# A change to a kernel

A Trainium2 kernel in raw Bass. Each change is traced through the code before it is run; then its result is given, and at the end why.

## The inputs

From the reference program:

~~~python
kernel_name = 'mk_flamingo_gated_d1_seqx_r4_b667d5'
~~~

The reference program's inputs, by name, type and shape:

~~~text
x: float32 [4, 512, 256]
ctx_1024: float32 [4, 1601, 256]
itok_BxS_0_511: int32 [4, 512]
g_xattn: float32 [1]
g_ffn: float32 [1]
L0_xattn_Wq: float32 [256, 256]
L0_xattn_Wkv: float32 [512, 256]
L0_xattn_Wo: float32 [256, 256]
L0_ffn_gate_w: float32 [8, 256]
L0_ffn_w1: float32 [8, 256, 1024]
L0_ffn_b1: float32 [8, 1024]
L0_ffn_w2: float32 [8, 1024, 256]
L0_ffn_b2: float32 [8, 256]
~~~

## The kernel

This version passes the check below. Parts that the changes do not touch are left out, as marked.

~~~python
import itertools
from contextlib import ExitStack, nullcontext
import concourse.bass as bass
from concourse import mybir
P = 128
F32 = mybir.dt.float32
F16 = mybir.dt.float16
BF16 = mybir.dt.bfloat16
I32 = mybir.dt.int32
U8 = mybir.dt.uint8
U32 = mybir.dt.uint32
ALU = mybir.AluOpType
# ... lines 13 to 19 left out
def flamingo_layer(nc, x, ctx_in, seg, g_xattn, g_ffn, Wq, Wkv, Wo, gate_w, w1, b1, w2, b2, out):
    B, S, D = x.shape
    CTX = ctx_in.shape[1]
    E, _, F = w1.shape
# ... lines 24 to 28 left out
    HALF = P // 2
    N_FULL = (B * S * TOP_K + E * (HALF - 1)) // P
    SURE = (B * S * TOP_K - E * HALF) // P
    PAIRS = E // 2
    NL = N_FULL + PAIRS
    JOBS = []
    for f in range(N_FULL):
        JOBS.append((False, f))
        if f % 6 == 0 and 0 < f < SURE:
            JOBS.append((True, f // 6 - 1))
    NT, ALWAYS = len(JOBS), SURE + PAIRS
    EVEN = [SURE // E + (r < SURE % E) for r in range(E)]
    FIRST_AT = [sum(EVEN[0:r]) for r in range(E)]
    assert NT == NL and JOBS.index((True, PAIRS - 1)) == ALWAYS - 4 and JOBS[ALWAYS] == (False, SURE)
    N_TOK = B * S
# ... lines 44 to 51 left out
    XD = D + E
    xd = nc.dram_tensor("tokens_split", (N_TOK, XD), F32).ap()
# ... lines 54 to 61 left out
    xd_v = xd.rearrange("(t p) d -> t p d", p=P)
    xd_comb = xd.rearrange("(t p) d -> p t d", p=P)[:, :, D:XD]
    out_rows = out.rearrange("b s d -> (b s) d")
    out_v = out_rows.rearrange("(t p) d -> t p d", p=P)
    with ExitStack() as ctx:
# ... lines 67 to 205 left out
        slot_odd = sb("slot_odd", [HALF, PAIRS], I32)
        slot_row = over(1740, NL).bitcast(I32)
# ... lines 208 to 212 left out
        xg = [sel0[:, XD * i:XD * i + XD] for i in range(4)]
        xg16 = [g[:, 0:D].bitcast(F16) for g in xg]
        xT = [sel0_16[:, 2176 + 512 * i:2688 + 512 * i].rearrange("p (a c) -> p a c", a=4) for i in range(2)]
        y_sb = [sel3[:, 256 * i:256 * i + 256] for i in range(4)]
# ... lines 217 to 247 left out
        names = """unused x_in0 x_in1 x_in2 x_in3 seg_in wkv_in ctx_in0 ctx_in1 wraw_in small_in w_in0 w_in1 consts cast_consts
# ... lines 249 to 256 left out
            rt shifts_ok rt_exp comb_ok rt_ps row_ps row_ok pad_hot_ok pad_ps pad_ok span_ps span_ok from_ps from_ok prev_ok tables list_ps tile_ps tile_ok prev_ps comb_in
            half_tables rows_ps
            slot_w_ok gathered0 gathered1 gathered2 gathered3 xT_ps xT_ok xT_in0 xT_in1 h_ps silu_ok hhi_ok hlo_ok y_half y_ps y_low_ok y_sum_ok y_ok scattered out_done""".split()
        s = {n: sem(n) for n in names}
        block = ctx.enter_context(nc.Block(no_gpsimd_drain=True))
        def wait(eng, name, value):
            if not isinstance(value, int) or value > 0:
                eng.wait_ge(s[name], value)
# ... lines 265 to 273 left out
        def expert_steps(step, lead, lag):
            for q in range(-lead, NT + lag):
                step(q, q % 4, lambda d: 0 <= q + d < NT)
# ... lines 277 to 288 left out
        def is_pair(q):
            return JOBS[q][0]
        def list_column(q):
            pair, n = JOBS[q]
            return N_FULL + n if pair else n
        def weight_column(q, i):
            return list_column(q) + i * PAIRS
        def scatters_ahead(q):
            return q + sum(pair for pair, _ in JOBS[0:max(q, 0)])
        def rows_of_half(i):
            return slice(HALF * i, HALF * i + HALF)
        def tile_count(eng):
            return eng.value_load(tiles_i[0:1, 0:1], min_val=SURE, max_val=N_FULL)
        def filled(eng, tiles, q):
            return eng.If(tiles > JOBS[q][1]) if q >= ALWAYS else nullcontext()
        def expert_at(eng, q):
            n = JOBS[q][1]
            return eng.value_load(tile_e[0:1, n:n + 1], min_val=0, max_val=E - 1)
        def expert_in_pair(eng, q, i):
            rank = 2 * JOBS[q][1] + i
# ... lines 309 to 314 left out
        def at(v):
            return slice(v, v + 1) if isinstance(v, int) else bass.ds(v, 1)
        def spread_mid(ap, n):
            return ap.rearrange("p (o c) -> p o c", o=1).to_broadcast([P, n, ap.shape[1]])
        def place(v):
            return w_parts[:, at(v), :, :].rearrange("p u a c -> p (u a c)").bitcast(F32)
        def part(v, a):
            return w_parts[:, at(v), a, :].rearrange("p u c -> p (u c)")
# ... lines 323 to 332 left out
        def weights_in(eng, t):
            e, k = t // 2, t % 2
            rows = (w1_rows, w2_rows)[k]
# ... lines 336 to 338 left out
            eng.dma_start(dst, rows[e * n:e * n + n, :].rearrange("(k p) n -> p k n", p=P)).then_inc(s[f"w_in{k}"], 16)
        @block.sync
        def _(sp):
# ... lines 342 to 350 left out
            def chunk(n, done, src, dst):
                sp.dma_start(ctx_g, ctx_rows[bass.ds(src, P), :]).then_inc(s["g_ctx"], 16)
                sp.wait_ge(s["g_kv"], n + 1)
                sp.dma_start(kv_all[bass.ds(dst, P), :], kv_g).then_inc(s["g_stored"], 16)
                wait(sp, "g_stored", done * 16 + 16)
                sp.sem_inc(s["unused"], 1)
            general = flag(sp)
            with sp.If(general > 0):
                with sp.Fori(0, B) as b:
# ... lines 360 to 363 left out
                    for i in range(WIN - 1):
                        sp.dma_start(kv_all[bass.ds(b * CTX_ROWS + (CTX + i), 1), :], kv_g[P - 1:P, :])\
                            .then_inc(s["g_stored"], 16)
                    wait(sp, "g_stored", b * (16 * (CHUNKS + WIN)) + 16 * (CHUNKS + WIN))
# ... lines 368 to 402 left out
            sp.wait_ge(s["rt"], RT_LIST)
            tiles = tile_count(sp)
            def tokens_turned(q):
                with filled(sp, tiles, q):
                    sp.wait_ge(s[f"gathered{q % 4}"], 16 * (q // 4 + 1))
                    wait(sp, "h_ps", q * 2 - 2)
# ... lines 409 to 415 left out
            wait(sp, "scattered", tiles * 16 + E * 16)
            sp.sem_inc(s["unused"], 1)
        @block.gpsimd
        def _(pool):
# ... lines 420 to 438 left out
            def first_norms(n, some):
                pool.wait_ge(s["aggr1"], some.stop)
                pool.tensor_scalar(rstd1[:, some], mv1[:, some, 1], EPS, None, ALU.add).then_inc(s["var1"], 1)
# ... lines 442 to 447 left out
            first_norms(1, slice(0, TPB))
# ... lines 449 to 457 left out
            def norms(u, n):
                some, i = slice(u % 4, u % 4 + n), norm_call(u)
                wait(pool, "x2_ok", u + n - 4)
                if u < LATE:
                    pool.wait_ge(s["squared"], u + n)
                    pool.tensor_scalar(var2[:, 0:n], mv2[:, some, 1], X_SCALE ** -2 / D ** 3, X_SCALE ** -2 * EPS,
                                       ALU.mult, ALU.add).then_inc(s["var2_ok"], 1)
                else:
                    pool.wait_ge(s["aggr2"], u + n - LATE)
                    pool.tensor_scalar(var2[:, 0:n], mv2[:, some, 1], EPS, X_SCALE ** -2, ALU.add, ALU.mult)\
                        .then_inc(s["var2_ok"], 1)
                pool.wait_ge(s["var2_ok"], i + 1)
                pool.tensor_tensor(rstd2[:, some], var2[:, 0:n], half[:, 0:n], ALU.pow).then_inc(s["rstd2_ok"], 1)
                if u == T - 1:
                    return
                pool.wait_ge(s["rstd2_ok"], i + 1)
                for c in range(some.start, some.stop):
                    last = pool.tensor_scalar(shift2[:, c:c + 1], mv2[:, c:c + 1, 0], rstd2[:, c:c + 1],
                                              -1.0 / D if u < LATE else -1.0, ALU.mult, ALU.mult)
                last.then_inc(s["shift2_ok"], 1)
            def gather(first, last):
                with pool.If(general < 1):
                    for u in range(first, last):
                        if u % TPB == 0:
                            pool.wait_ge(s[f"kv_out{u // TPB}"], 16)
                        wait(pool, "aT_ps", u - SLOTS + 1)
                        pool.indirect_dma_start(slot(u).rearrange("p j c -> p (j c)"), None, kv_near[u // TPB],
                                                bass.IndirectOffsetOnAxis(win_near[:, u:u + 1], 0))\
                            .then_inc(s[f"sel_in{u % SLOTS}"], 16)
                with pool.Else():
                    for u in range(first, last):
                        wait(pool, "aT_ps", u - SLOTS + 1)
                        pool.indirect_dma_start(slot(u).rearrange("p j c -> p (j c)"), None, kv_all,
                                                bass.IndirectOffsetOnAxis(win_all[:, u:u + 1], 0))\
                            .then_inc(s[f"sel_in{u % SLOTS}"], 16)
            def remainder(u):
                pool.wait_ge(s["x2hi_ok"], u + 1)
                pool.tensor_tensor(split_at(u)[:, D:2 * D], x2[:, u % 2, :], split_at(u)[:, 0:D], ALU.subtract)\
                    .then_inc(s["xsplit_ok"], 1)
            def shifts(some, found):
                pool.wait_ge(s["rt"], found)
                first = r_m8[:, some, 0:1].to_broadcast([P, some.stop - some.start, E])
                pool.tensor_tensor(r_tmp[:, some, :], logit[:, some, :], first, ALU.subtract).then_inc(s["shifts_ok"], 1)
            gather(0, TPB)
            first_norms(2, slice(TPB, T))
            for t in range(T - 1):
                if t >= 1:
                    values(t - 1)
                if t >= 4 and t % 2 == 0:
                    norms(t - 4, 2)
                if 0 < t < 3:
                    gather(t + 3, t + 4)
                elif t == 3:
                    gather(6, 8)
                elif 3 < t < T - 4:
                    gather(t + 4, t + 5)
                if 4 <= t < T - 2:
                    remainder(t - 4)
            values(T - 2)
            remainder(T - 6)
            norms(T - 4, 1)
            remainder(T - 5)
            norms(T - 3, 1)
            remainder(T - 4)
            norms(T - 2, 1)
            remainder(T - 3)
            shifts(slice(0, SEEN), RT_SEEN)
            norms(T - 1, 1)
            remainder(T - 2)
            remainder(T - 1)
            shifts(slice(SEEN, T), RT_TOP)
            pool.wait_ge(s["rt_exp"], 2)
            pool.wait_ge(s["rt"], RT_CUM)
            late = slice(SEEN, T)
            pool.tensor_scalar(r_p[:, late, :], r_ex[:, late, :], gate2[:, 0:1], None, ALU.mult).then_inc(s["comb_ok"], 1)
            pool.wait_ge(s["comb_ok"], 1)
            pool.tensor_tensor(r_p[:, late, :], r_p[:, late, :], r_m16[:, late, :], ALU.mult).then_inc(s["comb_ok"], 1)
            pool.wait_ge(s["rt"], RT_INVERSE)
            pool.wait_ge(s["comb_ok"], 2)
            pool.tensor_tensor(r_comb[:, late, :], r_p[:, late, :], inverse(late), ALU.mult).then_inc(s["comb_ok"], 1)
            for n in range(3):
                pool.wait_ge(s[f"xd_out{n}"], 16 * ((T - n + 2) // 3))
# ... lines 540 to 551 stand in the diff
                            turned(pool, q + 1)
                            for i in range(2):
                                product = pool.tensor_tensor(slot_w[:, at(weight_column(q + 1, i))],
                                                             xg[(k + 1) % 4][:, bass.ds(e[i] + D, 1)],
                                                             valid[:, at(column)], ALU.mult)
                            product.then_inc(s["slot_w_ok"], 1)
                        else:
                            e = expert_at(pool, q + 1)
# ... lines 560 to 592 stand in the diff
            act.dma_start(ctx0[:, 0, :], ctx_first[:, 0, :]).then_inc(s["ctx_in0"], 16)
            act.dma_start(xs[:, 0:TPB, :], x_v[:, 0:TPB, :]).then_inc(s["x_in0"], 16)
            act.dma_start(xs[:, TPB:2 * TPB, :], x_v[:, TPB:2 * TPB, :]).then_inc(s["x_in1"], 16)
            act.dma_start(gates[:, 0:1], g_xattn.rearrange("(o n) -> o n", o=1).to_broadcast([P, 1]))\
                .then_inc(s["small_in"], 16)
            act.dma_start(gates[:, 1:2], g_ffn.rearrange("(o n) -> o n", o=1).to_broadcast([P, 1]))\
                .then_inc(s["small_in"], 16)
            act.dma_start(b1_raw, b1.rearrange("e (c p) -> (e c) p", p=P)).then_inc(s["small_in"], 16)
            act.dma_start(b2_raw, b2.rearrange("e (c p) -> (e c) p", p=P)).then_inc(s["small_in"], 16)
            act.dma_start(gate_raw, gate_w).then_inc(s["small_in"], 16)
            act.wait_ge(s["ctxT_ps"], 1)
            act.activation(ctxT[:, 0, :, :].rearrange("p k c -> p (k c)"), ps[:, 0, 0:256], ACT.Copy)\
                .then_inc(s["ctxT_ok"], 1)
            act.wait_ge(s["wkvT_ps"], 1)
            act.activation(WkvT[:, 0, :], ps[:, 2, :], ACT.Copy).then_inc(s["wkvT_ok0"], 1)
            general = flag(act)
            def chunk(n):
                act.wait_ge(s["g_ctxT_ps"], n + 1)
                act.activation(ctxT_g.rearrange("p k c -> p (k c)"), ps[:, 6, 0:256], ACT.Copy).then_inc(s["g_ctxT"], 1)
                act.wait_ge(s["g_kv_ps"], n + 1)
                act.activation(kv_g, ps[:, 5, :], ACT.Copy).then_inc(s["g_kv"], 1)
            with act.If(general > 0):
                with act.Fori(0, B * (CHUNKS + 1)) as n:
                    chunk(n)
            def keys_values(b):
                act.wait_ge(s["kv_ps"], b + 1)
                act.activation(kv_sb[:, b, :], kv_bank[b], ACT.Copy).then_inc(s["kv_ok"], 1)
            keys_values(0)
            def first_x(u):
                act.wait_ge(s["shift1_ok"], 1 if u < TPB else 2)
                wait(act, "xnT_ps", u - 1)
                wait(act, "squared", u - 5)
                act.activation(xn[:, u % 2, :], xs[:, u, :], ACT.Identity, scale=rstd1[:, u:u + 1],
                               bias=shift1[:, u:u + 1]).then_inc(s["xn_ok"], 1)
            def first_turned(u):
                act.wait_ge(s["xnT_ps"], u + 1)
                wait(act, "q_ps", u)
                act.activation(xnT[:, :, :].rearrange("p k c -> p (k c)"), ps_t[:, 0:256], ACT.Copy)\
                    .then_inc(s["xnT_ok"], 1)
            def exponentials(t):
                act.wait_ge(s["shifted"], t + 1)
                act.activation(weight[t % 2].rearrange("p j h -> p (j h)"),
                               score[t % 2].rearrange("p j h -> p (j h)"), ACT.Exp,
                               scale=float(HD) ** -0.5).then_inc(s["exped"], 1)
            def attended(u):
                act.wait_ge(s["aT_ps"], u + 1)
                wait(act, "o_ps", u)
                act.activation(aT[:, :, :].rearrange("p k c -> p (k c)"), ps_a[:, 0:256], ACT.Copy)\
                    .then_inc(s["aT_ok"], 1)
            def squares(u):
                n = u % 2
                act.wait_ge(s["x1_ok"], u + 1)
                act.wait_ge(s["xnT_ps"], min(u + 5, T))
                act.activation(xn[:, n, :], xs[:, u, :], ACT.Square, scale=-float(D), bias=mv2[:, u % 4, 0:1],
                               accum_out=mv2[:, u % 4, 1:2]).then_inc(s["squared"], 1)
            def second_x(u):
                n, c = u % 2, u % 4
                act.wait_ge(s["shift2_ok"], norm_call(u) + 1)
                wait(act, "x2T_ps", u - 1)
                wait(act, "xsplit_ok", u - 1)
                act.activation(x2[:, n, :], xs[:, u, :], ACT.Identity, scale=rstd2[:, c:c + 1],
                               bias=shift2[:, c:c + 1]).then_inc(s["x2_ok"], 1)
            def first_half(u):
                if u < T - 1:
                    act.wait_ge(s["x2_ok"], u + 1)
                else:
                    act.wait_ge(s["x2_last"], 1)
                if u < T - 3:
                    wait(act, f"xd_out{u % 3}", 16 * (u // 3))
                act.activation(split_at(u)[:, 0:D], x2[:, u % 2, :], ACT.Copy).then_inc(s["x2hi_ok"], 1)
            def token_out(u):
                act.wait_ge(s["xsplit_ok"], u + 1)
                act.dma_start(xd_v[u][:, 0:D], split_at(u).bitcast(F32)).then_inc(s[f"xd_out{u % 3}"], 16)
            def second_turned(u):
                act.wait_ge(s["x2T_ps"], u + 1)
                wait(act, "logit_ps", u if u < LATE else u - 1)
                act.activation(x2T_at(u).rearrange("p k c -> p (k c)"), turned_at(u), ACT.Copy).then_inc(s["x2T_ok"], 1)
            def logits_kept(u):
                act.wait_ge(s["logit_ps"], u + 1)
                act.activation(logit[:, u, :], logits_at(u), ACT.Copy, scale=1.0 / X_SCALE).then_inc(s["logit_ok"], 1)
# ... lines 673 to 741 left out
            exponentials_of(slice(0, SEEN), 1)
# ... lines 743 to 748 left out
            act.wait_ge(s["rt"], RT_COMB)
            act.dma_start(xd_comb[:, 0:SEEN, :], r_comb[:, 0:SEEN, :]).then_inc(s["comb_in"], 16)
            exponentials_of(slice(SEEN, T), 2)
# ... lines 752 to 768 left out
            def split_weights(u):
                raw, to = unit_places(act, places, u)
                wait(act, "w_lo_ok", u - 1)
                act.activation(part(to, 0), place(raw), ACT.Copy, scale=W_SCALE).then_inc(s["w_hi_ok"], 1)
            act.wait_ge(s["rt"], RT_ORDER)
# ... lines 774 to 784 left out
            def rows_scaled(t):
                with filled(act, tiles, t):
                    if is_pair(t):
                        act.wait_ge(s["rows_ps"], JOBS[t][1] + 1)
                    else:
                        act.wait_ge(s["y_sum_ok"], t + 1)
                    act.wait_ge(s["slot_w_ok"], t + 1)
                    wait(act, "scattered", scatters_ahead(t - 3) * 16)
                    if is_pair(t):
                        for i in range(2):
                            rows = rows_of_half(i)
                            scaled = act.activation(y_sb[t % 4][rows, :], ps_rows[rows, :], ACT.Copy,
                                                    scale=slot_w[rows, at(weight_column(t, i))])
                        scaled.then_inc(s["y_ok"], 1)
                    else:
                        act.activation(y_sb[t % 4], y_low[t % 2], ACT.Copy, scale=slot_w[:, at(list_column(t))])                            .then_inc(s["y_ok"], 1)
            def moe(q, k, live):
                if live(-2) and q >= ALWAYS:
                    rows_scaled(q - 2)
                if live(0):
                    n = k % 2
                    with filled(act, tiles, q):
                        if is_pair(q):
                            experts, wide = [expert_in_pair(act, q, i) for i in range(2)], HALF
                        else:
                            experts, wide = [expert_at(act, q)], P
                        biases = [b1T[:, bass.ds(e * FC, FC)] for e in experts]
                        for c in range(FC):
                            if c % 4 == 0:
                                act.wait_ge(s["h_ps"], q * 2 + (c // 4 + 1))
                                wait(act, "hlo_ok", q * 2 - 4 + (c // 4 + 1))
                            for i, own in enumerate(biases):
                                cols = slice(c * P + i * wide, c * P + i * wide + wide)
# ... lines 818 to 820 left out
                if live(-2) and q < ALWAYS:
# ... lines 822 to 829 left out
            act.wait_ge(s["rt"], RT_LIST)
            tiles = tile_count(act)
            expert_steps(moe, 2, 2)
        @block.tensor
        def _(pe):
# ... lines 835 to 880 left out
            for o in range(2):
                for c in range(KC):
                    at = c * D + o * P
                    pe.transpose(ps[:, 6, at:at + P], wq_raw[:, o, c * P:c * P + P], ident[:, :])
                    mm = pe.transpose(ps[:, 7, at:at + P], wo_raw[:, o, c * P:c * P + P], ident[:, :])
            mm.then_inc(s["wT_ps"], 1)
            def query(u):
# ... lines 888 to 890 left out
                wait(pe, "kprod", u - 1)
# ... lines 892 to 894 left out
            def first_turn(u):
                pe.wait_ge(s["xn_ok"], u + 1)
                wait(pe, "xnT_ok", u)
# ... lines 898 to 900 left out
            def values(u):
                wait(pe, "aT_ok", u)
# ... lines 903 to 911 left out
            def outputs(u):
                pe.wait_ge(s["aT_ok"], u + 1)
                wait(pe, "x1_ok", u)
# ... lines 915 to 917 left out
            def second_turn(u):
# ... lines 919 to 922 left out
                if u < LATE:
                    wait(pe, "logit_ok", u)
# ... lines 925 to 996 left out
            pe.wait_ge(s["rt"], RT_CUM)
# ... lines 998 to 1006 left out
            pe.wait_ge(s["rt"], RT_FIRST)
# ... lines 1008 to 1022 left out
            pe.wait_ge(s["rt"], RT_ROWS)
            rows_into_list(0, 8)
            spin(4)
            pe.wait_ge(s["rt"], RT_ROWS + 1)
# ... lines 1027 to 1032 left out
            pe.wait_ge(s["rt"], RT_ROWS + 2)
            rows_into_list(16, 24)
            spin(2)
            pe.wait_ge(s["rt"], RT_ROWS + 3)
            rows_into_list(24, 2 * T).then_inc(s["list_ps"], 1)
            spin(72)
            pe.wait_ge(s["rt"], RT_LIST)
            tiles = tile_count(pe)
# ... lines 1041 to 1050 left out
            def weights_byte(unit, part, column):
                return ((unit * 2 + part) * UC + column) * 2
            def places(first, low, top, constants):
                registers = []
                for constant, start in constants:
                    register = pe.alloc_register(f"place_{next(place_names)}")
                    pe.reg_add(register, first, constant + start)
                    registers.append(register)
# ... lines 1059 to 1062 left out
            def weights_at(spot, n):
                return w_bytes[:, bass.ds(spot, n * 2)].bitcast(F16)
# ... lines 1065 to 1067 left out
            def down_places(q, firsts, c):
                if is_pair(q):
# ... lines 1070 to 1072 left out
            def up_first(q):
                if is_pair(q):
                    return [block_byte(pair_of[i], 0, E) for i in range(2)]
                return [block_byte(before_of[register(JOBS[q][1])], 0, E)]
            def down_first(q):
                if is_pair(q):
                    return [block_byte(pair_of[i], 1, E) for i in range(1, 3)]
                return [block_byte(expert_of[register(JOBS[q][1])], 0, E - 1)]
            def up_chunk(q, c, spots):
                n, wide = q % 2, HALF if is_pair(q) else P
                for side, own in enumerate(spots):
                    to, products = slice(c * P + side * wide, c * P + side * wide + wide), []
# ... lines 1085 to 1106 left out
            def pair_down_chunk(q, c, spots):
                n = q % 2
                for side, own in enumerate(spots):
                    rows = slice(c * P + side * HALF, c * P + side * HALF + HALF)
                    for j in range(KC):
                        sides = ps_y[n][:, j * D:j * D + D].rearrange("p (a r) -> p a r", a=2)
                        sides = sides[:, :, side * HALF:side * HALF + HALF]
                        pe.matmul(sides, weights_at(own[2 * j], P), h_both[n][:, :, rows],
                                  start=(c == 0 and j == 0 and side == 0), stop=False)
                        mm = pe.matmul(sides[:, 0, :], weights_at(own[2 * j + 1], P), h_hi[n][:, rows], start=False,
# ... lines 1117 to 1121 left out
            def down_chunk(q, c, spots):
                (pair_down_chunk if is_pair(q) else full_down_chunk)(q, c, spots)
            def pair_rows(q):
                m = JOBS[q][1]
                pe.wait_ge(s["y_sum_ok"], q + 1)
                if m > 0:
                    pe.wait_ge(s["y_ok"], JOBS.index((True, m - 1)) + 1)
# ... lines 1129 to 1131 left out
            def first_tokens(q):
                pe.wait_ge(s[f"gathered{q}"], 16)
# ... lines 1134 to 1139 left out
            def registers_for(f):
                n, some = register(f), slice(f, min(f + 4, N_FULL))
# ... lines 1142 to 1144 left out
            def weights_ready(q, units):
                pair, n = JOBS[q]
# ... lines 1147 to 1150 left out
            def moe(q, k, live):
                if q == -2:
                    registers_for(0)
                    first_place.append(up_first(0))
                    first_tokens(0)
                if q == 0:
                    pe.wait_ge(s["rt"], RT_PREV)
# ... lines 1158 to 1166 left out
                if q + 1 >= ALWAYS:
                    with filled(pe, tiles, q - 1):
                        first = down_first(q - 1)
                        pe.wait_ge(s["hlo_ok"], q * 2)
                        wait(pe, "y_sum_ok", q - 2)
                        for c in range(FC):
                            down_chunk(q - 1, c, down_places(q - 1, first, c))
                    if live(1):
                        with filled(pe, tiles, q + 1):
# ... lines 1176 to 1179 left out
                else:
# ... lines 1181 to 1183 left out
                    if live(1):
# ... lines 1185 to 1187 left out
                    if live(-1):
# ... lines 1189 to 1192 left out
                        wait(pe, "y_sum_ok", q - 2)
                    for c in range(FC):
                        if c % 4 == 0:
                            wait(pe, "hlo_ok", q * 2 - 1 + c // 4)
                        if q == -1 and c == 5:
                            first_tokens(1)
                        up_spots = up_places(up_at, c) if live(1) else None
                        down_spots = down_places(q - 1, down_at, c) if live(-1) else None
                        if live(1):
                            up_chunk(q + 1, c, up_spots)
                        if live(-1):
                            down_chunk(q - 1, c, down_spots)
                        if c == 3 and live(-2) and is_pair(q - 2):
                            pair_rows(q - 2)
                if q + 2 < NT:
                    pair, n = JOBS[q + 2]
                    if pair:
                        pe.reg_load(pair_of, order_i[0:1, 2 * n:2 * n + 3])
                    elif 0 < n < spare_at and n % 4 == 0:
                        if n == 4:
                            pe.wait_ge(s["rt"], RT_PLACES)
# ... lines 1214 to 1216 left out
            expert_steps(moe, 2, 1)
        @block.vector
        def _(dve):
# ... lines 1220 to 1228 left out
            v.tensor_scalar(steps[:, :], iota[:, 0:T], float(P), float(HALF), ALU.mult, ALU.add)\
# ... lines 1230 to 1236 left out
            v.tensor_scalar(e_row[:, :], ones16[0:E, :], tok_f[0:E, 0:1], -1.0, ALU.mult, ALU.add)\
                .then_inc(s["cast_consts"], 1)
            v.tensor_scalar(row16[:, :], ones16[:, 0:E], tok_f[:, 0:1], -1.0, ALU.mult, ALU.add)\
# ... lines 1240 to 1249 left out
            v.tensor_scalar(win_f[:, :], segt[:, :], float(1 - WIN), 0.0, ALU.add, ALU.max).then_inc(s["segt_ok"], 1)
            dve.wait_ge(s["segt_ok"], 2)
            v.tensor_scalar(win_near[:, :], win_f[:, :], float(P - WIN), None, ALU.min)
            for b in range(B):
                last = v.tensor_scalar(win_all[:, TPB * b:TPB * b + TPB], win_f[:, TPB * b:TPB * b + TPB],
                                       float(CTX - 1), float(b * CTX_ROWS), ALU.min, ALU.add)
# ... lines 1256 to 1273 left out
            def step(t):
                now, added = tiles_in(t, 0, -2)
                c, n = t % SLOTS, t % 2
                if now:
# ... lines 1278 to 1284 left out
                    v.tensor_reduce(score[n], keys.rearrange("p j (h d) -> p j h d", d=HD), AX_X, ALU.add)\
# ... lines 1286 to 1288 left out
                    v.tensor_tensor(score[n], score[n], m, ALU.add).then_inc(s["masked"], 1)
# ... lines 1290 to 1297 left out
                if now:
                    dve.wait_ge(s["exped"], t + 1)
                    wait(dve, "v_ok", t - 1)
                    v.tensor_reduce(den[:, :], weight[n].rearrange("p j h -> p h j"), AX_X, ALU.add)\
# ... lines 1302 to 1309 left out
            def residual(u):
# ... lines 1311 to 1314 left out
                if u < LATE:
                    wait(dve, "shift2_ok", norm_call(u - 4) + 1 if u >= 4 else 0)
                    v.scalar_tensor_tensor(out=row, in0=ps_o[:, 0:D], scalar=tanh_g[:, 0:1], in1=row, op0=ALU.mult,
                                           op1=ALU.add, accum_out=mv2[:, u % 4, 0:1]).then_inc(s["x1_ok"], 1)
                else:
                    v.scalar_tensor_tensor(out=row, in0=ps_o[:, 0:D], scalar=tanh_g[:, 0:1], in1=row,
                                           op0=ALU.mult, op1=ALU.add).then_inc(s["x1_ok"], 1)
                    dve.wait_ge(s["x1_ok"], u + 1)
                    v.bn_stats(st2[:, :], row).then_inc(s["stats2"], 1)
            def second_moments(u):
                dve.wait_ge(s["stats2"], u + 1 - LATE)
                wait(dve, "shift2_ok", norm_call(u - 4) + 1)
# ... lines 1327 to 1339 left out
            def link(ins):
                done[0] += 1
                ins.then_inc(s["rt"], 1)
                dve.wait_ge(s["rt"], done[0])
# ... lines 1344 to 1354 left out
            def chosen(some):
# ... lines 1356 to 1359 left out
                link(v.tensor_tensor(r_m16[:, some, :], r_oh[:, 0, some, :], r_oh[:, 1, some, :], ALU.add))
# ... lines 1361 to 1368 left out
            early, late = slice(0, SEEN), slice(SEEN, T)
# ... lines 1370 to 1376 left out
            link(v.tensor_reduce(r_sum[:, early], r_ex[:, early, :], AX_X, ALU.add))
# ... lines 1378 to 1385 left out
            link(v.tensor_tensor_scan(r_cum[:, :, :].rearrange("p e t -> p (e t)"), r_go[:, :, :].rearrange("p e t -> p (e t)"),
                                      r_members, 0.0, ALU.mult, ALU.add))
            assert done[0] == RT_CUM
            dve.wait_ge(s["rt_exp"], 2)
            link(v.tensor_reduce(r_sum[:, late], r_ex[:, late, :], AX_X, ALU.add))
# ... lines 1391 to 1395 left out
            link(v.tensor_reduce(r_tf[:, :], r_full[:, :, :], AX_X, ALU.add))
# ... lines 1397 to 1400 left out
            link(v.tensor_reduce(r_rank[:, :], r_more[:, :, :], AX_X, ALU.add))
            link(v.tensor_tensor(r_more[:, :, :], r_more[:, :, :], spread_mid(r_tf[:, :], E), ALU.mult))
            link(v.tensor_reduce(r_first[:, :], r_more[:, :, :], AX_X, ALU.add))
            assert done[0] == RT_FIRST
            base = ps_base.rearrange("p (t e) -> p t e", e=E)
            link(v.tensor_tensor(r_end[:, :], r_first[:, :], r_tf[:, :], ALU.add))
# ... lines 1407 to 1411 left out
            v.scalar_tensor_tensor(out=r_from[:, :, :], in0=spread_mid(r_first[:, :], T), scalar=float(P), in1=base,
                                   op0=ALU.mult, op1=ALU.add)
            link(v.scalar_tensor_tensor(out=r_over[:, :, :], in0=spread_mid(r_hop[:, :], T), scalar=float(N_FULL),
                                        in1=r_over[:, :, :], op0=ALU.add, op1=ALU.mult))
            link(v.scalar_tensor_tensor(out=r_from[:, :, :], in0=r_over[:, :, :], scalar=float(P), in1=r_from[:, :, :],
                                        op0=ALU.mult, op1=ALU.add))
# ... lines 1418 to 1420 left out
            with nc.allow_low_precision(reason="one whole number below 8192 and zeros"):
                link(v.tensor_reduce(r_slot[:, :, :], r_at[:, :, :, :], AX_X, ALU.add))
# ... lines 1423 to 1426 left out
            link(v.scalar_tensor_tensor(out=r_row[:, :], in0=tile_of, scalar=-float(P), in1=slots,
                                        op0=ALU.mult, op1=ALU.add))
# ... lines 1429 to 1432 left out
            def count(ins):
                done[0] += 1
                ins.then_inc(s["rt"], 1)
# ... lines 1436 to 1439 left out
            halves_of = [slice(T // 2 * h, T // 2 * h + T // 2) for h in range(2)]
# ... lines 1441 to 1443 left out
            for h in range(2):
                dve.wait_ge(s["rt"], RT_HOT + 1 + h)
# ... lines 1446 to 1462 left out
            with nc.allow_low_precision(reason="one small whole number and zeros"):
                link(v.tensor_reduce(order_i[:, 1:E + 1], r_by[:, :, :], AX_X, ALU.add))
# ... lines 1465 to 1471 left out
            link(v.tensor_tensor(l_full, l_full, l_tile[:, 0:N_FULL], ALU.add))
            link(v.scalar_tensor_tensor(out=l_full, in0=listed, scalar=0.5, in1=l_full, op0=ALU.is_lt, op1=ALU.mult))
            link(v.scalar_tensor_tensor(out=slot_row[:, 0:N_FULL], in0=listed, scalar=-1.0, in1=l_full,
                                        op0=ALU.add, op1=ALU.add))
# ... lines 1476 to 1479 left out
            assert done[0] == RT_LIST
# ... lines 1481 to 1485 left out
            def half_list():
                listed = ps_list[:, N_FULL + 1:NL + 1]
                for i in range(2):
                    rows = rows_of_half(i)
                    pads, known = (ps_half[rows, E * n:E * n + E].rearrange("p (m i) -> p i m", i=2)[:, i, :] for n in range(2))
                    link(v.scalar_tensor_tensor(out=h_pad[rows, :], in0=known, scalar=0.5,
                                                in1=tok_f[rows, 0:1].to_broadcast([HALF, PAIRS]),
                                                op0=ALU.is_lt, op1=ALU.mult))
                    link(v.tensor_tensor(h_pad[rows, :], h_pad[rows, :], pads, ALU.add))
                link(v.scalar_tensor_tensor(out=h_pad[:, :], in0=listed, scalar=0.5, in1=h_pad[:, :],
                                            op0=ALU.is_lt, op1=ALU.mult))
                link(v.scalar_tensor_tensor(out=slot_row[:, N_FULL:NL], in0=listed, scalar=-1.0, in1=h_pad[:, :],
                                            op0=ALU.add, op1=ALU.add))
                link(v.tensor_copy(slot_odd[:, :], slot_row[HALF:P, N_FULL:NL]))
                assert done[0] == RT_HALF
            def experts_above():
                link(v.tensor_scalar(r_key[:, :], r_rank[:, :], -1.0, None, ALU.add))
# ... lines 1503 to 1505 left out
                link(v.tensor_reduce(r_prev[:, :], r_by[:, :, :], AX_X, ALU.add))
# ... lines 1507 to 1515 left out
            tiles = tile_count(dve)
            expert_of = [dve.alloc_register(f"own_expert_{n}") for n in range(4)]
            def halves(q, n, h):
                cols = slice(512 * h, 512 * h + 512)
                dve.wait_ge(s["silu_ok"], q * FC + 4 * (h + 1))
                wait(dve, "y_ps" if h else "y_half", q - 1)
# ... lines 1522 to 1525 left out
            def moe(q, k, live):
# ... lines 1527 to 1535 left out
                if live(0):
                    with filled(dve, tiles, q):
# ... lines 1538 to 1540 left out
                if q + 1 >= ALWAYS:
                    if live(-1):
                        rows_out(q, k, m)
                if live(1):
                    with filled(dve, tiles, q + 1):
                        halves(q + 1, m, 0)
                if q + 1 < ALWAYS and live(-1):
                    (pair_out if is_pair(q - 1) else rows_out)(q, k, m)
            def rows_out(q, k, m):
                with filled(dve, tiles, q - 1):
                    t, f = q - 1, JOBS[q - 1][1]
                    if f % 4 == 0:
                        some = slice(f, min(f + 4, N_FULL))
                        dve.reg_load(expert_of[0:some.stop - f], tile_e[0:1, some])
                    own = b2_rows[:, bass.ds(dve.snap(expert_of[f % 4], min_val=0, max_val=E - 1) * D, D)]
                    dve.wait_ge(s["y_ps"], q)
                    wait(dve, "y_ok", q - 2)
                    if t == 0:
                        dve.wait_ge(s["b2_in"], 16)
                    v.scalar_tensor_tensor(out=y_low[m], in0=own, scalar=H_SCALE * W_SCALE, in1=ps_y[m][:, D:2 * D],
                                           op0=ALU.mult, op1=ALU.add).then_inc(s["y_low_ok"], 1)
                    wait(dve, "y_low_ok", q)
                    v.tensor_tensor(y_low[m], ps_y[m][:, 0:D], y_low[m], ALU.add).then_inc(s["y_sum_ok"], 1)
            def pair_out(q, k, m):
                sides = ps_y[m].rearrange("p (j a r) -> p a j r", j=KC, a=2)
                own = [b2T[:, bass.ds(expert_in_pair(dve, q - 1, i) * KC, KC)].rearrange("p (j o) -> p j o", o=1)
                       .to_broadcast([P, KC, HALF]) for i in range(2)]
                dve.wait_ge(s["y_ps"], q)
                wait(dve, "y_ok", q - 2)
                for i in range(2):
                    rows = rows_of_half(i)
                    low = v.scalar_tensor_tensor(out=y_turn[m][:, :, rows], in0=own[i], scalar=H_SCALE * W_SCALE,
                                                 in1=sides[:, 1, :, rows], op0=ALU.mult, op1=ALU.add)
                low.then_inc(s["y_low_ok"], 1)
                wait(dve, "y_low_ok", q)
                v.tensor_tensor(y_turn[m], sides[:, 0, :, :], y_turn[m], ALU.add).then_inc(s["y_sum_ok"], 1)
            expert_steps(moe, 2, 1)
RT_SEEN, RT_COMB = 2, 8
RT_TOP, RT_CUM, RT_INVERSE, RT_FIRST, RT_HOT, RT_ROWS, RT_ORDER = 10, 13, 15, 22, 30, 35, 41
RT_SLOT, RT_LIST, RT_PREV, RT_PLACES, RT_HALF = 45, 47, 51, 52, 59
# ... lines 1581 to 1583 left out
def kernel(**inputs):
# ... lines 1585 to 1590 left out
    for name in _INS:
        a = _np.ascontiguousarray(inputs[name])
        arrays[f"in_{name}"] = a
        args.append(nc.dram_tensor(f"in_{name}", a.shape, _mybir.dt.from_np(a.dtype), kind="ExternalInput").ap())
    shape = inputs["x"].shape
    args.append(nc.dram_tensor("out_0", shape, _mybir.dt.float32, kind="ExternalOutput").ap())
# ... lines 1597 to 1599 left out
~~~

## The check

Each version is built for the chip and then run in the instruction-level simulator with its race detector on. The run must end, and the outputs must be finite and agree with the reference within bounds. A version can fail by a data race, a semaphore race, a deadlock, NaN or inf, wrong values, a read of memory that it has not written, or a refusal by the build. The simulator fills memory that was never written with NaN and refuses most reads of bytes that still belong to an earlier tile. The race detector takes semaphore waits and drains, with what follows from them, as order. Queue order serves between TensorE's matmuls and transposes, except in the row-tile case below; on another engine it does not order a compute instruction's write after an earlier compute instruction's read, whatever the distance. It also counts as data races, when nothing orders them, two engines on one PSUM bank and 32-partition quadrant, reads included; two matmuls from different row tiles of one tiling mode into one bank and quadrant; and two Pool instructions in which different Q7 cores both read or both write the same 16 partitions, the cores being counted from each operand's start partition. A wait on an engine's compute instruction covers its earlier compute instructions. Most reads of SBUF or PSUM bytes last written under another tensor's name are refused, padding included.

## Change 1, to the kernel above

~~~diff
--- before.py
+++ after.py
@@ -540,12 +540,25 @@
             pool.wait_ge(s["comb_in"], 32)
             pool.wait_ge(s["rt"], RT_SLOT)
             tiles = []
+            def tokens_gathered(q):
+                if q == JOBS.index((True, 0)):
+                    pool.wait_ge(s["rt"], RT_HALF)
+                wait(pool, "slot_w_ok", q - 3)
+                pool.indirect_dma_start(xg[q % 4], None, xd,
+                                        bass.IndirectOffsetOnAxis(slot_row[:, at(list_column(q))], 0))\
+                    .then_inc(s[f"gathered{q % 4}"], 16)
+            def scattered_to(q, rows, column, n):
+                wait(pool, "scattered", n * 16)
+                pool.wait_ge(s["y_ok"], q + 1)
+                pool.indirect_dma_start(out_rows, bass.IndirectOffsetOnAxis(column, 0), y_sb[q % 4][rows, :], None,
+                                        compute_op=ALU.add).then_inc(s["scattered"], 16)
+            for q in range(4):
+                tokens_gathered(q)
+            pool.wait_ge(s["rt"], RT_LIST)
+            tiles = tile_count(pool)
             def moe(q, k, live):
                 if live(1):
-                    if q == -1:
-                        pool.wait_ge(s["rt"], RT_LIST)
-                        tiles.append(tile_count(pool))
-                    with filled(pool, tiles[0] if tiles else None, q + 1):
+                    with filled(pool, tiles, q + 1):
                         column = list_column(q + 1)
                         if is_pair(q + 1):
                             e = [expert_in_pair(pool, q + 1, i) for i in range(2)]
@@ -560,33 +573,19 @@
                             turned(pool, q + 1)
                             pool.tensor_tensor(slot_w[:, at(column)], xg[(k + 1) % 4][:, bass.ds(e + D, 1)],
                                                valid[:, at(column)], ALU.mult).then_inc(s["slot_w_ok"], 1)
-                if live(4):
-                    with filled(pool, tiles[0] if tiles else None, q + 4):
-                        if q + 4 == JOBS.index((True, 0)):
-                            pool.wait_ge(s["rt"], RT_HALF)
-                        wait(pool, "slot_w_ok", q + 1)
-                        pool.indirect_dma_start(xg[k], None, xd,
-                                                bass.IndirectOffsetOnAxis(slot_row[:, at(list_column(q + 4))], 0))\
-                            .then_inc(s[f"gathered{k}"], 16)
+                if live(5):
+                    with filled(pool, tiles, q + 5):
+                        tokens_gathered(q + 5)
+                if live(-2) and is_pair(q - 2):
+                    scattered_to(q - 2, slice(HALF, P), slot_odd[:, at(JOBS[q - 2][1])], scatters_ahead(q - 2) + 1)
                 if live(-1):
                     if q == 1:
                         pool.wait_ge(s["out_in"], 16 * T)
-                    with filled(pool, tiles[0] if tiles else None, q - 1):
-                        y, column = y_sb[(k + 3) % 4], list_column(q - 1)
-                        wait(pool, "scattered", scatters_ahead(q - 1) * 16)
-                        pool.wait_ge(s["y_ok"], q)
-                        if is_pair(q - 1):
-                            even, m = slot_row[0:HALF, at(column)], JOBS[q - 1][1]
-                            pool.indirect_dma_start(out_rows, bass.IndirectOffsetOnAxis(even, 0), y[0:HALF, :], None,
-                                                    compute_op=ALU.add).then_inc(s["scattered"], 16)
-                            pool.wait_ge(s["scattered"], scatters_ahead(q - 1) * 16 + 16)
-                            pool.indirect_dma_start(out_rows, bass.IndirectOffsetOnAxis(slot_odd[:, at(m)], 0),
-                                                    y[HALF:P, :], None, compute_op=ALU.add).then_inc(s["scattered"], 16)
-                        else:
-                            pool.indirect_dma_start(out_rows, bass.IndirectOffsetOnAxis(slot_row[:, at(column)], 0),
-                                                    y, None, compute_op=ALU.add).then_inc(s["scattered"], 16)
-            expert_steps(moe, 4, 1)
-            wait(pool, "scattered", tiles[0] * 16 + E * 16)
+                    with filled(pool, tiles, q - 1):
+                        rows = slice(0, HALF if is_pair(q - 1) else P)
+                        scattered_to(q - 1, rows, slot_row[rows, at(list_column(q - 1))], scatters_ahead(q - 1))
+            expert_steps(moe, 1, 1)
+            wait(pool, "scattered", tiles * 16 + E * 16)
             pool.sem_inc(s["unused"], 1)
         @block.scalar
         def _(act):
~~~

### Trace

1. Hunks in the order of the diff.
 - `tokens_gathered(q)`: gather of job q into `xg[q % 4]`, waits on `rt` and `slot_w_ok`, increments `gathered{q % 4}`.
 - `scattered_to(q, rows, column, n)`: one accumulating scatter from `y_sb[q % 4]`, waits on `scattered` and `y_ok`, increments `scattered`.
 - Gathers 0 to 3 are issued before `RT_LIST`, and `tiles` becomes a plain value.
 - In `moe`, the gather ahead moves from q+4 to q+5. A pair's second scatter moves to step q+2 of that pair.
 - `expert_steps(moe, 4, 1)` becomes `(moe, 1, 1)`, and the final wait uses `tiles`.

2. Sizes. `rows_into_list(24, 2 * T)` as the fourth group of eight suggests T = 16, so 4096 routed rows with TOP_K 2. With E = 8: N_FULL = (4096 + 504) // 128 = 35, SURE = (4096 - 512) // 128 = 28, PAIRS = 4, NL = 39. Pairs follow f = 6, 12, 18, 24, at jobs 7, 14, 21, 28. ALWAYS = 32, so `JOBS.index((True, PAIRS - 1)) == ALWAYS - 4` gives 28 = 28, and NT = 39. The printed assertion holds.

3. Is every job gathered once? The preamble gives 0..3. Steps run q = -1..39, and `live(5)` gives jobs 4 (q = -1) through 38 (q = 33). Before, q = -4..34 with q+4 gave 0..38. `slot_w` runs for jobs 0..38 in both. The coverage is equal.

4. Can a gather overwrite `xg` while it is read? At step q, gather q+5 targets `xg[(q + 1) % 4]`, last used by job q+1. In the same step the code has done `turned(pool, q + 1)` and the product with `.then_inc(s["slot_w_ok"], 1)`. The gather waits for `slot_w_ok` >= (q+5)-3 = q+2, which is the increment of job q+1. Step -1: gather 4 waits for 1, `xg[0]`. Step 10: gather 15 waits for 12, `xg[3]`. Step 33: gather 38 waits for 35, `xg[2]`. The pool's own read is closed.

5. The other reader of `xg` is the transposition, by PE for jobs 0 and 1 and by sync after `gathered`. The earlier code issued gather q+4 after `turned(pool, q + 1)`, one job of slack more; the new code relies on `turned` for the very job. The body of `turned` is left out. It is the printed call just before the pool reads gathered data, and the list of semaphores holds `xT_ok`, `xT_in0`, `xT_in1`; the call's name matches a wait on these, and a finished transposition has read its source. The slack is lost only if `turned` waits for the gather alone, which no printed line shows. This remains the one open place on `xg`.

6. Do gathers 0 to 3 read written indices? `pool.wait_ge(s["rt"], RT_SLOT)` precedes them. The write `out=slot_row[:, 0:N_FULL]` is one instruction for all 35 columns, and gathers 0 to 2 already used it after that same wait. Gather 3 reads column 3 from it. None of 0..3 is a pair, and `slot_w_ok` waits of q-3 <= 0 drop out in `wait`. `xd` is complete through the `xd_out` and `comb_in` waits above.

7. Does `xg[3]` still hold something live? It is `sel0[:, 792:1056]`, with `xT` starting at 1088 floats. Gather 3 used to follow `RT_LIST` and job 0's product. Among what is newly unordered with it are vector's links 46 and 47, plus PE work before the first tokens. The layout of their temporaries is left out. The work of `experts_above`, after `RT_LIST`, cannot be placed there, since the earlier gather 3 did not wait for it either. No printed line places anything in that range.

8. `tiles` before `RT_LIST`? `tile_count(pool)` follows `pool.wait_ge(s["rt"], RT_LIST)`, and the preamble gathers do not use it. `filled(pool, tiles, q + 5)` opens an If first at q = 27. `tiles > JOBS[...]` is on a loaded value, as before. Both jobs and their increments skip under the same condition, so counts agree.

9. Pair scatters. For p = 7, `scatters_ahead(7)` = 7. Step 8: even half waits for 112, then issues. Step 9: `live(-2) and is_pair(7)`, odd half waits for (7+1)*16 = 128, then job 8 waits for `scatters_ahead(8)` = 9, 144. Last pair 28: ahead = 31; even at step 29 waits for 496, odd at step 30 for 512, job 29 for 33*16 = 528. Every scatter waits for all earlier ones to be complete, so no two accumulates meet, as the Trainium skill's DMA page asks. No increment of `scattered` is concurrent with another.

10. Operands: `y_sb[q % 4][rows, :]` with q-1 equals the old `y_sb[(k + 3) % 4]`. Even uses `slot_row[0:64]`, odd uses `slot_odd` on 64 partitions with rows 64..127, both as before. `slot_odd` is written by the last link of `half_list`, covered by the RT_HALF wait at step 2. The total at the end is tiles + 2*4 = tiles + E, matching `tiles * 16 + E * 16`.

11. Is `y_sb` reused too early? `rows_scaled(t)` waits for `scatters_ahead(t - 3) * 16`, all scatters of job t-4. For t = 11 that is ahead(8) = 9, including the odd half of job 7, now issued at step 9. The buffer is safe.

12. Does the later odd scatter close a cycle? On another engine it is needed first by `rows_scaled(p + 4)`. Before it the pool passes `turned(pool, p + 3)`. Sync's transposition for p+3 waits for `h_ps` >= 2(p+3)-2, that is the up products of jobs through p+1, which PE issues at its step p. `rows_scaled(p + 4)` comes at act step p+6, so it does not precede any of this. For p = 28, `turned` of 31 needs job 29's up products, while `rows_scaled(32)` is at act step 34. No cycle.

13. The RT_HALF wait moves from step 3 to step 2, before the scatter of job 1. With the pool stopped there, `slot_w_ok` is 4, so `y_ok` can reach 4, act can finish the activations of job 6, and vector can get through its step 5. `half_list` is called in left-out lines. Its links are 2*2+1+1+1 = 7, from RT_PLACES 52 to 59, and PE waits for RT_PLACES at its step 2. Vector therefore reaches link 52 about then, and a call of `half_list` at step 5 or earlier does not hang. The call site itself is unseen; the gather of job 7 needs it early in either version.

14. Does step 1 still order `out`? `pool.wait_ge(s["out_in"], 16 * T)` stands before the scatter of job 0. The first `live(-2)` pair scatter is at step 9, later. Closed.

15. Weighing: counts, order of scatters and coverage all close. The riskiest new access is gather q+5 into `xg[(q + 1) % 4]`, closed by `wait(pool, "slot_w_ok", q - 3)` after `turned(pool, q + 1)`. Residual risks are the unseen body of `turned`, the unseen layout under `xg[3]` and the unseen place of `half_list`. The forecast is a pass.

Verdict before the run: it passes the check (chance of passing: 88 in 100).

### Result

The version passed the check. It also gave the right result on a Trainium2 chip.

## Why change 1 passed

A near version failed with a semaphore race:

~~~text
SemaphoreRace: Pool (I-928) waits for semaphore $239 scattered >= 16, which can be met by Pool (I-879) (incremented it to 16) and also by Pool (I-904) (incremented it to 32): on hardware the wait may pass after either.
~~~

From that version to this one:

~~~diff
--- before.py
+++ after.py
@@ -541,10 +541,23 @@
             pool.wait_ge(s["rt"], RT_SLOT)
             tiles = []
+            def tokens_gathered(q):
+                if q == JOBS.index((True, 0)):
+                    pool.wait_ge(s["rt"], RT_HALF)
+                wait(pool, "slot_w_ok", q - 3)
+                pool.indirect_dma_start(xg[q % 4], None, xd,
+                                        bass.IndirectOffsetOnAxis(slot_row[:, at(list_column(q))], 0))\
+                    .then_inc(s[f"gathered{q % 4}"], 16)
+            def scattered_to(q, rows, column, n):
+                wait(pool, "scattered", n * 16)
+                pool.wait_ge(s["y_ok"], q + 1)
+                pool.indirect_dma_start(out_rows, bass.IndirectOffsetOnAxis(column, 0), y_sb[q % 4][rows, :], None,
+                                        compute_op=ALU.add).then_inc(s["scattered"], 16)
+            for q in range(4):
+                tokens_gathered(q)
+            pool.wait_ge(s["rt"], RT_LIST)
+            tiles = tile_count(pool)
             def moe(q, k, live):
                 if live(1):
-                    if q == -1:
-                        pool.wait_ge(s["rt"], RT_LIST)
-                        tiles.append(tile_count(pool))
-                    with filled(pool, tiles[0] if tiles else None, q + 1):
+                    with filled(pool, tiles, q + 1):
                         column = list_column(q + 1)
                         if is_pair(q + 1):
@@ -561,31 +574,17 @@
                             pool.tensor_tensor(slot_w[:, at(column)], xg[(k + 1) % 4][:, bass.ds(e + D, 1)],
                                                valid[:, at(column)], ALU.mult).then_inc(s["slot_w_ok"], 1)
-                if live(4):
-                    with filled(pool, tiles[0] if tiles else None, q + 4):
-                        if q + 4 == JOBS.index((True, 0)):
-                            pool.wait_ge(s["rt"], RT_HALF)
-                        wait(pool, "slot_w_ok", q + 1)
-                        pool.indirect_dma_start(xg[k], None, xd,
-                                                bass.IndirectOffsetOnAxis(slot_row[:, at(list_column(q + 4))], 0))\
-                            .then_inc(s[f"gathered{k}"], 16)
+                if live(5):
+                    with filled(pool, tiles, q + 5):
+                        tokens_gathered(q + 5)
+                if live(-2) and is_pair(q - 2):
+                    scattered_to(q - 2, slice(HALF, P), slot_odd[:, at(JOBS[q - 2][1])], scatters_ahead(q - 2) + 1)
                 if live(-1):
                     if q == 1:
                         pool.wait_ge(s["out_in"], 16 * T)
-                    with filled(pool, tiles[0] if tiles else None, q - 1):
-                        y, column = y_sb[(k + 3) % 4], list_column(q - 1)
-                        wait(pool, "scattered", scatters_ahead(q - 1) * 16 - 16)
-                        pool.wait_ge(s["y_ok"], q)
-                        if is_pair(q - 1):
-                            even, m = slot_row[0:HALF, at(column)], JOBS[q - 1][1]
-                            pool.indirect_dma_start(out_rows, bass.IndirectOffsetOnAxis(even, 0), y[0:HALF, :], None,
-                                                    compute_op=ALU.add).then_inc(s["scattered"], 16)
-                            pool.wait_ge(s["scattered"], scatters_ahead(q - 1) * 16 + 16)
-                            pool.indirect_dma_start(out_rows, bass.IndirectOffsetOnAxis(slot_odd[:, at(m)], 0),
-                                                    y[HALF:P, :], None, compute_op=ALU.add).then_inc(s["scattered"], 16)
-                        else:
-                            pool.indirect_dma_start(out_rows, bass.IndirectOffsetOnAxis(slot_row[:, at(column)], 0),
-                                                    y, None, compute_op=ALU.add).then_inc(s["scattered"], 16)
-            expert_steps(moe, 4, 1)
-            wait(pool, "scattered", tiles[0] * 16 + E * 16)
+                    with filled(pool, tiles, q - 1):
+                        rows = slice(0, HALF if is_pair(q - 1) else P)
+                        scattered_to(q - 1, rows, slot_row[rows, at(list_column(q - 1))], scatters_ahead(q - 1))
+            expert_steps(moe, 1, 1)
+            wait(pool, "scattered", tiles * 16 + E * 16)
             pool.sem_inc(s["unused"], 1)
         @block.scalar
~~~

The place most easily broken is the order of the accumulating scatters into `out_rows`, because a pair's two halves are now issued one step apart. `wait(pool, "scattered", n * 16)` in `scattered_to` keeps it right, with n equal to every scatter already issued. Job 7's even half waits for 7 * 16 = 112 and its odd half for 128. Job 8 then waits for 9 * 16 = 144.

The near version waited for `scatters_ahead(q - 1) * 16 - 16`. Job 0 got -16 and job 1 got 0, so neither waited. Job 2 waited for 16 with both scatters in flight. By the counts these are I-879 (to 16) and I-904 (to 32), and I-928 waits before job 2's scatter, the only printed Pool wait for `scattered` >= 16. Either completion can supply the 16, as the message says.

The deciding rule comes from the message: a wait must not be one that different increments, not ordered with each other or after the wait, can meet. The Trainium skill's DMA page adds the reason on the chip. Increments of two DMAs in flight can fill one count together, and a write that lands inside an accumulate's read and write is lost.

The gather moved ahead stays behind the Pool's own read: gather q+5 waits for `slot_w_ok` >= q+2, which is job q+1's product on the same `xg` slot.

The trace in hindsight. The forecast was right. Step 9 decided it: 112, 128 and 144 for the first pair, and 496, 512 and 528 for the last, recount correctly, and each equals all the scatters issued before. Step 15 ranked the `xg` gather as riskiest, while the near version broke at the wait of step 9. Step 5 rested on the unseen body of `turned`, step 7 on the unseen layout near `xg[3]`, and step 13 on the unseen call of `half_list`. The simulator pass settles the three doubts for the checker. The chip run shows a right result, but does not by itself prove the order in steps 5 and 7.

To carry over. When accumulating scatters that share one semaphore are split or moved to other steps, recount for the first jobs and around each split one that the wait in front of every scatter equals 16 times all the scatters issued before it. One fewer leaves two in flight, and if the next wait is one fewer too, either can meet it.
